# A change to a kernel

A Trainium2 kernel in raw Bass. Each change is traced through the code before it is run; then its result is given, and at the end why.

## The inputs

From the reference program:

~~~python
kernel_name = 'mk_cond_resid_d1_seqx_r2_8d1098'
_drawn_inputs = setup_inputs
def setup_inputs(seed: int=0):
    np.random.seed(seed)
    _w = jnp.asarray
    def _rec_inputs():
        import jax
        import jax.numpy as jnp
        _rk = jax.random.key(seed)
        x = -0.0003929 + 0.9999 * jax.random.normal(jax.random.fold_in(_rk, 1), (64, 128, 2048), jnp.float32)
        _lenS = 128 - jax.random.randint(jax.random.fold_in(_rk, 7), (64,), 0, max(1, 128 // 4) + 1, jnp.int32)
        _lenS2 = 128 - jax.random.randint(jax.random.fold_in(_rk, 8), (64,), 0, max(1, 128 // 4) + 1, jnp.int32)
        itok_B_8_3872 = jax.random.randint(jax.random.fold_in(_rk, 11), (64,), 8, 3873, jnp.int32)
        return (x, itok_B_8_3872)
    x, itok_B_8_3872 = _rec_inputs()
    def _L0_cond_setup():
        import math
        import jax, jax.numpy as jnp
        import numpy as np
        H, N, B, L = (128, 64, 16, 2048)
        DT_MIN, DT_MAX = (0.001, 0.1)
        def _get_kernel(log_dt, C, log_A_real, A_imag, length):
            Cc = C[..., 0] + 1j * C[..., 1]
            dt = jnp.exp(log_dt)
            A = -jnp.exp(log_A_real) + 1j * A_imag
            dtA = A * dt[:, None]
            P = dtA[:, :, None] * jnp.arange(length, dtype=jnp.float32)
            Cs = Cc * (jnp.exp(dtA) - 1.0) / A
            K = 2.0 * jnp.einsum('hn,hnl->hl', Cs, jnp.exp(P)).real
            return K
        key = jax.random.key(seed)
        ks = jax.random.split(key, 6)
        u = jax.random.normal(ks[0], (B, H, L), dtype=jnp.float32)
        length = jax.random.randint(ks[1], (B,), 0, L)
        log_dt = jax.random.uniform(ks[2], (H,), dtype=jnp.float32) * (math.log(DT_MAX) - math.log(DT_MIN)) + math.log(DT_MIN)
        C = jax.random.normal(ks[3], (H, N, 2), dtype=jnp.float32)
        log_A_real = jnp.log(0.5 * jnp.ones((H, N), dtype=jnp.float32))
        A_imag = math.pi * jnp.broadcast_to(jnp.arange(N, dtype=jnp.float32), (H, N))
        D = jax.random.normal(ks[4], (H,), dtype=jnp.float32)
        return {'u': u, 'length': length, 'log_dt': log_dt, 'C': C, 'log_A_real': log_A_real, 'A_imag': A_imag, 'D': D}
    _L0_cond_all = _L0_cond_setup()
    _L0_cond_in = {k: v for k, v in _L0_cond_all.items() if k in ('log_dt', 'C', 'log_A_real', 'A_imag', 'D')}
    del _L0_cond_all
    return {'x': x, 'itok_B_8_3872': itok_B_8_3872, 'L0_cond_log_dt': _L0_cond_in['log_dt'], 'L0_cond_C': _L0_cond_in['C'], 'L0_cond_log_A_real': _L0_cond_in['log_A_real'], 'L0_cond_A_imag': _L0_cond_in['A_imag'], 'L0_cond_D': _L0_cond_in['D']}
def setup_inputs(seed=0):
    import zlib
    import numpy as np
    out = dict(_drawn_inputs(seed))
    spreads = {'L0_cond_log_A_real': (-0.6931471824645996, 0.2)}
    factors = {}
    for name, (base, spread) in spreads.items():
        noise = np.random.default_rng([zlib.crc32(name.encode()), seed]).standard_normal(out[name].shape)
        drawn = base * np.exp(spread * noise) if base else spread * noise
        out[name] = jnp.asarray(drawn.astype(out[name].dtype))
    for name, factor in factors.items():
        out[name] = (out[name] * factor).astype(out[name].dtype)
    return out
~~~

## The kernel

This version passes the check below. Lines that stand in the diff are not repeated here, as marked.

~~~python
import math
from contextlib import ExitStack
import concourse.bass as bass
from concourse import mybir
ALU = mybir.AluOpType
ACT = mybir.ActivationFunctionType
F32 = mybir.dt.float32
F32R = mybir.dt.float32r
I32 = mybir.dt.int32
B, H, L, N = 64, 128, 2048, 64
P = 128
BLK = 128
CHUNK = 2 * BLK
HALF = L // 2
CPH = HALF // CHUNK
NC = 2 * CPH
SQ = 16
SLOTS = 6
GROUPS = H // SLOTS
KROW = 384
PAD = BLK - 1
POWERS = [2 ** k for k in range(11)]
NPOW = len(POWERS)
ZCOLS = [(1, 7), (2, 6), (3, 5), (5, 8)]
# ... lines 25 to 30 stand in the diff
        def sb(name, shape, dt=F32):
            return ctx.enter_context(nc.sbuf_tensor(name, shape, dt))
        def sem(name):
            return ctx.enter_context(nc.semaphore(name))
        krows = nc.dram_tensor("krows", [H, KROW], F32)
# ... lines 36 to 42 stand in the diff
        wide = sb("wide", [P, 3 * NPOW * N])
        em1 = sb("em1", [P, N])
        cs = sb("cs", [P, 8, N])
        nat = sb("nat", [P, NSPEC, P])
        spec = sb("spec", [P, NSPEC, H])
        ident = sb("ident", [P, P])
        dmask = sb("dmask", [P, N])
        W1 = sb("W1", [P, 2, H, SQ])
        W2 = sb("W2", [P, 2, H, SQ])
        B1 = sb("B1", [P, 1, H, SQ])
        B2 = sb("B2", [P, 1, H, SQ])
        q1 = sb("q1", [P, H * 8])
        q2 = sb("q2", [P, H * 8])
        q3 = sb("q3", [P, H * 8])
# ... lines 57 to 63 stand in the diff
        uhi = [[sb(f"uhi{i}{p}", [P, NC * B], F32R) for p in range(2)] for i in range(2)]
        ulo = [[sb(f"ulo{i}{p}", [P, NC * B], F32R) for p in range(2)] for i in range(2)]
        uod = [sb(f"uod{i}", [P, NC * B]) for i in range(2)]
        zhi = [sb(f"zhi{i}", [P, NC * B], F32R) for i in range(2)]
        zlo = [sb(f"zlo{i}", [P, NC * B], F32R) for i in range(2)]
        ehi = [sb(f"ehi{i}", [P, 2 * P], F32R) for i in range(2)]
        elo = [sb(f"elo{i}", [P, 2 * P], F32R) for i in range(2)]
        rot = [sb(f"rot{i}", [P, 12, N], F32R) for i in range(2)]
        tw1 = sb("tw1", [P, 2, SQ, SQ])
        tw2 = sb("tw2", [P, 2, SQ, SQ])
        pf = [sb(f"pf{i}", [P, 2, CHUNK]) for i in range(2)]
        fhi = [sb(f"fhi{i}", [P, CHUNK], F32R) for i in range(2)]
        flo = [sb(f"flo{i}", [P, CHUNK], F32R) for i in range(2)]
        traw = [sb(f"traw{i}", [P, CHUNK]) for i in range(2)]
        thi = [sb(f"thi{i}", [P, CHUNK], F32R) for i in range(2)]
        tlo = [sb(f"tlo{i}", [P, CHUNK], F32R) for i in range(2)]
        npn = NPOW * N
        def view(t, a=0):
            return t[:, a:a + npn].rearrange("p (k n) -> p k n", n=N)
        ta, tb, tc_, arg = q1[:, 0:npn], q2[:, 0:npn], q3[:, 0:npn], view(q4)
        mag, lre = view(xs[4]), view(xs[5])
        flatb = bsel[:].rearrange("p h i -> p (h i)")
# ... lines 86 to 92 stand in the diff
        xt = [bank("xt_even"), bank("xt_odd")]
# ... lines 94 to 99 stand in the diff
        s_dve = sem("s_dve")
        s_gp = sem("s_gp")
        s_ang = sem("s_ang")
        s_sin = sem("s_sin")
        s_lam = sem("s_lam")
        s_nata = sem("s_nata")
        s_nat = sem("s_nat")
# ... lines 107 to 113 stand in the diff
        s_k = sem("s_k")
        s_ksb = sem("s_ksb")
        s_gpa = sem("s_gpa")
        s_kz = sem("s_kz")
        s_kd = sem("s_kd")
        s_x = [sem(f"s_x{i}") for i in range(SLOTS)]
        s_out = [sem(f"s_out{i}") for i in range(SLOTS)]
        s_t = [sem(f"s_t{i}") for i in range(2)]
        s_tr = sem("s_tr")
        s_et = sem("s_et")
        s_in = sem("s_in")
        s_l = sem("s_l")
        s_intra = sem("s_intra")
        s_y = sem("s_y")
        s_uhi = [sem(f"s_uhi{p}") for p in range(2)]
        s_ulo = [sem(f"s_ulo{p}") for p in range(2)]
        s_uod = sem("s_uod")
        s_zhi = sem("s_zhi")
        s_zlo = sem("s_zlo")
        s_ehi = sem("s_ehi")
        s_elo = sem("s_elo")
        s_fhi = sem("s_fhi")
        s_flo = sem("s_flo")
        s_thi = sem("s_thi")
        s_tlo = sem("s_tlo")
        s_pred = sem("s_pred")
        s_pf = sem("s_pf")
        s_r = sem("s_r")
        x_v = x.rearrange("b h (m f t) -> h f b m t", f=2, t=CHUNK)
        o_v = out.rearrange("b h (m f t) -> h f b m t", f=2, t=CHUNK)
        def groups(eng, body):
            for j in range(SLOTS):
                body(0, j)
            with eng.Fori(1, GROUPS - 1) as g:
                for j in range(SLOTS):
# ... lines 149 to 154 stand in the diff
            return g + (j + d) // SLOTS, (j + d) % SLOTS
        def chan(g, j):
# ... lines 157 to 177 stand in the diff
        def _(sp):
            sp.dma_start(prm[:, 0:1], log_dt.rearrange("(h a) -> h a", a=1)).then_inc(s_prm, 16)
# ... lines 180 to 186 stand in the diff
                for f in range(2):
                    sp.dma_start(xs[j][f * B:(f + 1) * B, :].rearrange("p (m t) -> p m t", t=CHUNK),
                                 x_v[chan(g, j), f]).then_inc(s_x[j], 16)
            def store(g, j):
                for f in range(2):
                    sp.dma_start(o_v[chan(g, j), f],
                                 xs[j][f * B:(f + 1) * B, :].rearrange("p (m t) -> p m t", t=CHUNK)).then_inc(s_out[j], 16)
            def load_t(g, j):
                src = bass.AP(krows.ap().tensor, chan(g, j) * KROW, [[1, P], [1, CHUNK]])
                sp.dma_start(traw[j % 2][:], src).then_inc(s_t[j % 2], 16)
            for j in range(3):
# ... lines 198 to 204 stand in the diff
            sp.wait_ge(s_kz, 16)
            sp.wait_ge(s_kd, 16 * 8)
            for j in range(2):
                load_t(0, j)
            def slot(g, j):
                h = chan(g, j)
                if exists(g, j, 3):
                    if exists(g, j, -3):
                        sp.wait_ge(s_out[(j + 3) % SLOTS], 32 * on(g, j, 3)[0])
                    load_x(*on(g, j, 3))
                if exists(g, j, 2):
                    sp.wait_ge(s_intra, h + 1)
                    load_t(*on(g, j, 2))
                if exists(g, j, -1):
                    sp.wait_ge(s_pred, 2 * h)
                    store(*on(g, j, -1))
            groups(sp, slot)
            sp.wait_ge(s_pred, 2 * H)
            store((H - 1) // SLOTS, (H - 1) % SLOTS)
            for j in range(SLOTS):
                sp.wait_ge(s_out[j], 32 * len(range(j, H, SLOTS)))
        @block.gpsimd
        def _(pool):
            done = [0]
            def link(ins):
                done[0] += 1
                ins.then_inc(s_gp, 1)
                pool.wait_ge(s_gp, done[0])
            link(pool.memset(zpad[:], 0.0))
            link(pool.memset(ident[:], 0.0))
# ... lines 235 to 253 stand in the diff
                if exists(g, j, -2):
                    pool.wait_ge(s_et, h - 1)
                    pool.wait_ge(s_flo, h - 1)
                w1 = W1[:, :, h].unsqueeze(3).broadcast_to([P, 2, SQ, SQ])
                w2 = W2[:, :, h].unsqueeze(3).broadcast_to([P, 2, SQ, SQ])
                b1 = B1[:, 0, h].unsqueeze(1).unsqueeze(1).broadcast_to([P, 2, SQ, SQ])
                b2 = B2[:, 0, h].unsqueeze(1).unsqueeze(1).broadcast_to([P, 2, SQ, SQ])
                if exists(g, j, -1):
                    pool.wait_ge(s_pf, h)
                pool.tensor_tensor(tw1[:], w1, b1, ALU.mult).then_inc(s_gpa, 1)
                pool.tensor_tensor(tw2[:], w2, b2, ALU.mult).then_inc(s_gpa, 1)
                pool.wait_ge(s_gpa, 2 * h + 2)
                pool.tensor_tensor(pf[k][:], tw1[:].rearrange("p a b c -> p a (b c)"),
                                   tw2[:].rearrange("p a b c -> p a (b c)"), ALU.subtract).then_inc(s_pf, 1)
                if exists(g, j, -2):
                    pool.wait_ge(s_l, 3 * h - 3)
                pool.tensor_tensor(rot[k][:], dmask[:].unsqueeze(1).broadcast_to([P, 12, N]),
                                   RV[:, h].unsqueeze(2).broadcast_to([P, 12, N]), ALU.mult).then_inc(s_r, 1)
            groups(pool, channel)
        @block.scalar
# ... lines 274 to 279 stand in the diff
            act.activation(sh.rearrange("p k n -> p (k n)"), flat, ACT.Sin, scale=0.5).then_inc(s_sin, 1)
            act.wait_ge(s_lam, 1)
            for part in (slice(0, N), slice(N, 2 * N)):
                copy(nat[:, 0:16:2, part], lre[:, 0:8, :])
                ins = copy(nat[:, 1:16:2, part], lim[:, 0:8, :])
            ins.then_inc(s_nata, 1)
            for q in range((NSPEC + 3) // 4):
# ... lines 287 to 301 stand in the diff
            def e_high(g, j):
                act.wait_ge(s_et, chan(g, j) + 1)
                copy(ehi[j % 2][:], e_bank(j)).then_inc(s_ehi, 1)
            def f_high(g, j):
                act.wait_ge(s_pf, chan(g, j) + 1)
                if exists(g, j, -2):
                    act.wait_ge(s_y, 2 * chan(g, j) - 2)
                copy(fhi[j % 2][:], pf[j % 2][:, 1, ::-1]).then_inc(s_fhi, 1)
            def t_high(g, j):
                act.wait_ge(s_t[j % 2], 16 * (chan(g, 0) // 2 + j // 2 + 1))
                copy(thi[j % 2][:], traw[j % 2][:, ::-1]).then_inc(s_thi, 1)
            def z_high(g, j, level):
                h = chan(g, j)
                if level:
                    act.wait_ge(s_l, 3 * h + level)
                else:
                    act.wait_ge(s_in, h + 1)
                a, b = (B * c for c in ZCOLS[level])
                copy(zhi[j % 2][:, a:b], vb[j % 2][:, a:b]).then_inc(s_zhi, 1)
            def slot(g, j):
                one, two = on(g, j, 1), on(g, j, 2)
                has1, has2 = exists(g, j, 1), exists(g, j, 2)
                if has1:
                    f_high(*one)
                    x_odd(*one)
                    z_high(*one, 0)
                    t_high(*one)
                    z_high(*one, 1)
                if has2:
                    e_high(*two)
                if has1:
                    z_high(*one, 2)
                if has2:
                    x_high(*two, 0)
# ... lines 336 to 345 stand in the diff
        def _(dve):
            done = [0]
            def link(ins):
# ... lines 349 to 354 stand in the diff
            ROUND = 1.5 * 2.0 ** 23
            def exp(dst, src, n, minus1=None):
                k, r, q, i = ta[:, 0:n], tb[:, 0:n], tc_[:, 0:n], ti[:, 0:n]
                link(dve.tensor_scalar(r, src, -87.0, 87.0, ALU.max, ALU.min))
                link(dve.tensor_scalar(k, r, LOG2E, ROUND, ALU.mult, ALU.add))
                link(dve.tensor_scalar(k, k, ROUND, None, ALU.subtract))
                link(dve.scalar_tensor_tensor(out=r, in0=k, scalar=-LN2A, in1=r, op0=ALU.mult, op1=ALU.add))
                link(dve.scalar_tensor_tensor(out=r, in0=k, scalar=-LN2B, in1=r, op0=ALU.mult, op1=ALU.add))
                dve.tensor_scalar(i, k, 127.0, float(2 ** 23), ALU.add, ALU.mult)
                link(dve.tensor_scalar(q, r, 1.0 / math.factorial(7), None, ALU.mult))
                for d in range(6, 0, -1):
                    link(dve.scalar_tensor_tensor(out=q, in0=q, scalar=1.0 / math.factorial(d), in1=r,
                                                  op0=ALU.add, op1=ALU.mult))
                two_k = i.bitcast(F32)
                link(dve.scalar_tensor_tensor(out=dst, in0=q, scalar=1.0, in1=two_k, op0=ALU.add, op1=ALU.mult))
                if minus1 is not None:
                    m = minus1.shape[1]
# ... lines 372 to 384 stand in the diff
            c2 = round((2 * math.pi - c1) * 2 ** 21) / 2 ** 21
            c3 = 2 * math.pi - c1 - c2
            flat = ang.rearrange("p k n -> p (k n)")
            link(dve.tensor_scalar(ta, flat, 1.0 / (2 * math.pi), ROUND, ALU.mult, ALU.add))
            link(dve.tensor_scalar(ta, ta, ROUND, None, ALU.subtract))
            for c in (c1, c2, c3):
# ... lines 391 to 397 stand in the diff
            dve.tensor_tensor(lim.rearrange("p k n -> p (k n)"), m, f, ALU.mult)
            link(dve.tensor_tensor(ta, m, ta, ALU.mult))
            dve.tensor_tensor(lre.rearrange("p k n -> p (k n)"), m, ta, ALU.add).then_inc(s_lam, 1)
            dve.wait_ge(s_lam, 1)
            l1r, l1i, n1, n2, dn, t1, cr, ci = (cs[:, i, :] for i in range(8))
            ar, ai = ex0[:, 1:1 + N], aim[:]
            link(dve.tensor_tensor(l1r, em1[:], ta[:, 0:N], ALU.add))
            l1i = lim[:, 0, :]
            dve.tensor_tensor(dn, ar, ar, ALU.mult)
            link(dve.tensor_tensor(t1, ai, ai, ALU.mult))
            link(dve.tensor_tensor(dn, dn, t1, ALU.add))
            link(dve.reciprocal(dn, dn))
            dve.tensor_tensor(n1, l1i, ai, ALU.mult)
            link(dve.tensor_tensor(t1, l1r, ar, ALU.mult))
            link(dve.tensor_tensor(n1, n1, t1, ALU.subtract))
            dve.tensor_tensor(n2, l1r, ai, ALU.mult)
            link(dve.tensor_tensor(t1, l1i, ar, ALU.mult))
            link(dve.scalar_tensor_tensor(out=n2, in0=n2, scalar=-1.0, in1=t1, op0=ALU.mult, op1=ALU.subtract))
            link(dve.tensor_tensor(n1, n1, dn, ALU.mult))
            link(dve.tensor_tensor(n2, n2, dn, ALU.mult))
            c_re = cin[:].rearrange("p (n c) -> p c n", c=2)[:, 0, :]
            c_im = cin[:].rearrange("p (n c) -> p c n", c=2)[:, 1, :]
            dve.tensor_tensor(cr, c_re, n1, ALU.mult)
            link(dve.tensor_tensor(t1, c_im, n2, ALU.mult))
            link(dve.tensor_tensor(cr, cr, t1, ALU.subtract))
            dve.tensor_tensor(ci, c_re, n2, ALU.mult)
            link(dve.tensor_tensor(t1, c_im, n1, ALU.mult))
            link(dve.tensor_tensor(ci, ci, t1, ALU.add))
            re, im = slice(0, N), slice(N, 2 * N)
            def put(row, part, src, factor=1.0):
                return dve.tensor_scalar(nat[:, row, part], src, factor, None, ALU.mult)
            put(S_X1, re, lre[:, 0, :])
            put(S_X1, im, lim[:, 0, :])
            put(S_X2, re, lim[:, 0, :])
            put(S_X2, im, lre[:, 0, :], -1.0)
            put(S_Y1, re, cr, 2.0)
            put(S_Y1, im, ci, -2.0)
            put(S_Y2, re, ci, 2.0)
            put(S_Y2, im, cr, 2.0)
            for q in range(3):
                put(S_R + 2 * q, re, lre[:, 8 + q, :])
                put(S_R + 2 * q, im, lim[:, 8 + q, :], -1.0)
# ... lines 440 to 471 stand in the diff
            def f_low(g, j):
                dve.wait_ge(s_fhi, chan(g, j) + 1)
                less(flo[j % 2][:], pf[j % 2][:, 1, ::-1], fhi[j % 2][:]).then_inc(s_flo, 1)
            def t_low(g, j):
                dve.wait_ge(s_thi, chan(g, j) + 1)
                less(tlo[j % 2][:], traw[j % 2][:, ::-1], thi[j % 2][:]).then_inc(s_tlo, 1)
            def z_low(g, j, level):
                a, b = (B * c for c in ZCOLS[level])
                dve.wait_ge(s_zhi, 4 * chan(g, j) + level + 1)
                less(zlo[j % 2][:, a:b], vb[j % 2][:, a:b], zhi[j % 2][:, a:b]).then_inc(s_zlo, 1)
            def choose(g, j, part):
                a = part * 512
                dve.copy_predicated(xs[j][:, a:a + 512], mask[:, a:a + 512], yb[j % 2][part][:]).then_inc(s_pred, 1)
            def slot(g, j):
                h = chan(g, j)
                one, two, back = on(g, j, 1), on(g, j, 2), on(g, j, -1)
                has1, has2, hasb = exists(g, j, 1), exists(g, j, 2), exists(g, j, -1)
                if hasb:
                    dve.wait_ge(s_y, 2 * h)
                if has1:
                    f_low(*one)
                if hasb:
                    choose(*back, 0)
                if has1:
                    z_low(*one, 0)
                if hasb:
                    choose(*back, 1)
                if has1:
                    t_low(*one)
                    z_low(*one, 1)
                if has2:
                    e_low(*two)
                if has1:
                    z_low(*one, 2)
                if has2:
                    x_low(*two, 0)
                    x_low(*two, 1)
# ... lines 509 to 516 stand in the diff
                dve.wait_ge(s_y, 2 * H - 1 + part)
                choose((H - 1) // SLOTS, (H - 1) % SLOTS, part)
        @block.tensor
        def _(pe):
            pe.wait_ge(s_pool0, 1)
            pe.wait_ge(s_nata, 1)
            for q in range((NSPEC + 3) // 4):
                n = min(4, NSPEC - 4 * q)
                if q == 4:
                    pe.wait_ge(s_nat, 1)
# ... lines 527 to 543 stand in the diff
                    b = 2 * c + par
                    mm = pe.transpose(xt[par][:, c * P:(c + 1) * P], xs[j][:, b * BLK:(b + 1) * BLK], ident[:])
                mm.then_inc(s_tr, 1)
            def turn_e(g, j):
                pe.wait_ge(s_pf, chan(g, j) + 1)
                if exists(g, j, -3):
                    pe.wait_ge(s_pred, 2 * chan(g, j) - 4)
                pe.transpose(e_bank(j)[:, 0:P], pf[j % 2][:, 0, 0:P], ident[:])
                pe.transpose(e_bank(j)[:, P:2 * P], pf[j % 2][:, 0, P:2 * P], ident[:]).then_inc(s_et, 1)
            def three(o, a_hi, a_lo, b_hi, b_lo, start, stop):
                pe.matmul(o, a_hi, b_hi, start=start, stop=False, skip_group_check=True)
                pe.matmul(o, a_hi, b_lo, start=False, stop=False, skip_group_check=True)
                return pe.matmul(o, a_lo, b_hi, start=False, stop=stop, skip_group_check=True)
            def chunk_sums(g, j):
                h, k = chan(g, j), j % 2
                cols = slice(0, (NC - 1) * B)
                pe.wait_ge(s_elo, h + 1)
                if exists(g, j, -2):
                    pe.wait_ge(s_zlo, 4 * h - 4)
                for par in range(2):
                    pe.wait_ge(s_ulo[par], h + 1)
                    e = slice(par * P, (par + 1) * P)
                    mm = three(vb[k][:, B:NC * B], ehi[k][:, e], elo[k][:, e], uhi[k][par][:, cols],
                               ulo[k][par][:, cols], par == 0, False)
                mm.then_inc(s_in, 1)
            def hop(g, j, level):
                h, k = chan(g, j), j % 2
                if level == 0:
                    pe.wait_ge(s_r, h + 1)
                pe.wait_ge(s_zlo, 4 * h + level + 1)
                a, b, by = HOPS[level]
                w = [rot[k][:, 4 * level + 2 * i:4 * level + 2 * i + 2, :].rearrange("p c n -> p (c n)")
                     for i in range(2)]
                cols = slice(B * a, B * b)
                three(vb[k][:, B * (a + by):B * (b + by)], w[0], w[1], zhi[k][:, cols], zlo[k][:, cols], False,
                      level == 2).then_inc(s_l, 1)
            def y_cols(g, j, c):
                return yb[j % 2][c // 2][:, (c % 2) * CHUNK:(c % 2 + 1) * CHUNK]
            def toep_even(g, j, c):
                k, b = j % 2, slice(c * P, (c + 1) * P)
                if c == 0:
                    pe.wait_ge(s_tlo, chan(g, j) + 1)
                    if exists(g, j, -2):
                        pe.wait_ge(s_pred, 2 * chan(g, j) - 2)
                three(y_cols(g, j, c), uhi[k][0][:, b], ulo[k][0][:, b], thi[k][:], tlo[k][:], c % 2 == 0, False)
            def toep_odd(g, j, c):
                k, b = j % 2, slice(c * P, (c + 1) * P)
                if c == 0:
                    pe.wait_ge(s_uod, chan(g, j) + 1)
                mm = pe.matmul(y_cols(g, j, c)[:, BLK:2 * BLK], uod[k][:, b], traw[k][:, :BLK - 1:-1], start=False,
                               stop=False, skip_group_check=True)
                if c == CPH - 1:
                    mm.then_inc(s_intra, 1)
            def from_state(g, j, c):
                k, b = j % 2, slice(c * P, (c + 1) * P)
                if c == 0:
                    pe.wait_ge(s_flo, chan(g, j) + 1)
                    pe.wait_ge(s_zlo, 4 * chan(g, j) + 4)
                mm = three(y_cols(g, j, c), zhi[k][:, b], zlo[k][:, b], fhi[k][:], flo[k][:], False, c % 2 == 1)
                if c % 2:
                    mm.then_inc(s_y, 1)
            def slot(g, j):
                here, one, two = (g, j), on(g, j, 1), on(g, j, 2)
                has0, has1, has2 = exists(g, j, 0), exists(g, j, 1), exists(g, j, 2)
                if has1:
                    chunk_sums(*one)
                if has0:
                    toep_even(*here, 0)
                    toep_odd(*here, 0)
                    toep_even(*here, 1)
                    toep_odd(*here, 1)
                    toep_even(*here, 2)
                if has1:
                    hop(*one, 0)
                if has0:
                    toep_odd(*here, 2)
                    toep_even(*here, 3)
                    toep_odd(*here, 3)
                if has2:
                    turn_e(*two)
                    turn_x(*two, 0)
                if has1:
                    hop(*one, 1)
                if has2:
                    turn_x(*two, 1)
                if has0:
                    from_state(*here, 0)
                    from_state(*here, 1)
                if has1:
                    hop(*one, 2)
# ... lines 634 to 643 stand in the diff
def kernel(**inputs):
    import numpy as _np
    import concourse.bacc as _bacc
    from concourse import mybir as _mybir
    from concourse.bass_utils import run_bass_kernel_spmd as _run
    nc = _bacc.Bacc("TRN2", target_bir_lowering=False, num_devices=1)
    arrays, args = {}, []
    for name in _INS:
        a = _np.ascontiguousarray(inputs[name])
        arrays[f"in_{name}_dram"] = a
        args.append(nc.dram_tensor(f"in_{name}_dram", a.shape, _mybir.dt.from_np(a.dtype), kind="ExternalInput").ap())
    out = nc.dram_tensor("out_0_dram", inputs["x"].shape, _mybir.dt.float32, kind="ExternalOutput").ap()
    s4d_kernel(nc, *args, out)
    r = _run(nc, [arrays], core_ids=[0])
    return r.results[0]["out_0_dram"]
~~~

## The check

Each version is built for the chip and then run in the instruction-level simulator with its race detector on. The run must end, and the outputs must be finite and agree with the reference within bounds. A version can fail by a data race, a semaphore race, a deadlock, NaN or inf, wrong values, a read of memory that it has not written, or a refusal by the build. The simulator fills memory that was never written with NaN and refuses most reads of bytes that still belong to an earlier tile.

## Change 1, to the kernel above

~~~diff
--- before.py
+++ after.py
@@ -25,6 +25,7 @@
 HOPS = [(1, 7, 1), (1, 6, 2), (0, 4, 4)]
 S_X1, S_X2, S_Y1, S_Y2, S_R = 16, 17, 18, 19, 20
 NSPEC = 26
+XSPLIT = 32
 def s4d_kernel(nc, x, length, log_dt, C, log_A_real, A_imag, D, out):
     ctx = ExitStack()
     with ctx:
@@ -36,7 +37,8 @@
         prm = sb("prm", [P, 1 + N])
         cin = sb("cin", [P, 2 * N])
         aim = sb("aim", [P, N])
-        drow = sb("drow", [1, H])
+        dall = sb("dall", [P, H])
+        dsel = sb("dsel", [P, 1])
         ilen = sb("ilen", [P, 1], I32)
         flen = sb("flen", [P, 1])
         ex0 = sb("ex0", [P, 1 + N])
@@ -57,7 +59,6 @@
         q4 = sb("q4", [P, H * 8])
         RV = sb("RV", [P, H, 12])
         bsel = sb("bsel", [P, H, SQ])
-        onei = sb("onei", [1, 8, SQ])
         zpad = sb("zpad", [P, PAD + 2])
         mask = sb("mask", [P, HALF], I32)
         xs = [sb(f"xs{i}", [P, HALF]) for i in range(SLOTS)]
@@ -86,7 +87,6 @@
         sn, sh = view(flatb), view(flatb, npn)
         ang, lim = view(wide), view(wide, npn)
         ti = wide[:, 2 * npn:3 * npn].bitcast(I32)
-        dexp = wide[0:1, 0:H * SQ].rearrange("p (h i) -> p h i", i=SQ)
         ksb = nat[:, 0:SQ, :]
         def bank(name):
             return ctx.enter_context(nc.psum_tensor(name, [P, 512], F32))
@@ -94,6 +94,8 @@
         vb = [bank(f"v{i}") for i in range(2)]
         yb = [[bank(f"y{i}{k}") for k in range(2)] for i in range(2)]
         pro = [xt[0], xt[1], vb[0], vb[1], yb[0][0], yb[0][1], yb[1][0]]
+        mexp = q4[:, 0:6 * N]
+        kbank = [vb[0], vb[1], yb[0][0], yb[1][0]]
         s_prm = sem("s_prm")
         s_len = sem("s_len")
         s_pool0 = sem("s_pool0")
@@ -107,7 +109,10 @@
         s_turn = sem("s_turn")
         s_spec = sem("s_spec")
         s_btab = sem("s_btab")
-        s_dexp = sem("s_dexp")
+        s_xtab = sem("s_xtab")
+        s_rhi = sem("s_rhi")
+        s_kfin = sem("s_kfin")
+        s_xini = sem("s_xini")
         s_ytab = sem("s_ytab")
         s_bsel = sem("s_bsel")
         s_tabs = sem("s_tabs")
@@ -149,6 +154,7 @@
                     body(g, j)
             for h in range((GROUPS - 1) * SLOTS, H):
                 body(h // SLOTS, h % SLOTS)
+        rvl = RV[:].rearrange("p h (q l c) -> p q l c h", q=3, l=2)
         def e_bank(j):
             return yb[(j + 1) % 2][1][:, 0:2 * P]
         def on(g, j, d):
@@ -157,21 +163,21 @@
             return g * SLOTS + j
         def exists(g, j, d):
             return not isinstance(g, int) or 0 <= chan(g, j) + d < H
-        def double(eng, link, t1, t2, part, first, ua, ub):
+        def double(eng, link, t1, t2, part, first, ua, ub, lo=0, hi=H):
             m = 1
             for k in range(4):
-                c = spec[:, 2 * (first + k), :].unsqueeze(2).broadcast_to([P, H, m])
-                s = spec[:, 2 * (first + k) + 1, :].unsqueeze(2).broadcast_to([P, H, m])
+                c = spec[:, 2 * (first + k), lo:hi].unsqueeze(2).broadcast_to([P, hi - lo, m])
+                s = spec[:, 2 * (first + k) + 1, lo:hi].unsqueeze(2).broadcast_to([P, hi - lo, m])
                 old = slice(SQ - m, SQ)
                 new = slice(SQ - 2 * m, SQ - m)
-                a = ua[:, 0:H * m].rearrange("p (h m) -> p h m", m=m)
-                b = ub[:, 0:H * m].rearrange("p (h m) -> p h m", m=m)
-                eng.tensor_tensor(a, t1[:, part, :, old], c, ALU.mult)
-                link(eng.tensor_tensor(b, t2[:, part, :, old], s, ALU.mult))
-                link(eng.tensor_tensor(t1[:, part, :, new], a, b, ALU.subtract))
-                eng.tensor_tensor(a, t2[:, part, :, old], c, ALU.mult)
-                link(eng.tensor_tensor(b, t1[:, part, :, old], s, ALU.mult))
-                link(eng.tensor_tensor(t2[:, part, :, new], a, b, ALU.add))
+                a = ua[:, 0:(hi - lo) * m].rearrange("p (h m) -> p h m", m=m)
+                b = ub[:, 0:(hi - lo) * m].rearrange("p (h m) -> p h m", m=m)
+                eng.tensor_tensor(a, t1[:, part, lo:hi, old], c, ALU.mult)
+                link(eng.tensor_tensor(b, t2[:, part, lo:hi, old], s, ALU.mult))
+                link(eng.tensor_tensor(t1[:, part, lo:hi, new], a, b, ALU.subtract))
+                eng.tensor_tensor(a, t2[:, part, lo:hi, old], c, ALU.mult)
+                link(eng.tensor_tensor(b, t1[:, part, lo:hi, old], s, ALU.mult))
+                link(eng.tensor_tensor(t2[:, part, lo:hi, new], a, b, ALU.add))
                 m *= 2
         block = ctx.enter_context(nc.Block())
         @block.sync
@@ -180,7 +186,7 @@
             sp.dma_start(prm[:, 1:1 + N], log_A_real).then_inc(s_prm, 16)
             sp.dma_start(cin[:], C.rearrange("h n c -> h (n c)")).then_inc(s_prm, 16)
             sp.dma_start(aim[:], A_imag).then_inc(s_prm, 16)
-            sp.dma_start(drow[:], D.rearrange("(a h) -> a h", a=1)).then_inc(s_prm, 16)
+            sp.dma_start(dall[:], D.rearrange("(a h) -> a h", a=1).broadcast_to([P, H])).then_inc(s_len, 16)
             for f in range(2):
                 sp.dma_start(ilen[f * B:(f + 1) * B, :], length.rearrange("(b a) -> b a", a=1)).then_inc(s_len, 16)
             def load_x(g, j):
@@ -198,7 +204,7 @@
                 load_x(0, j)
             sp.wait_ge(s_pool0, 1)
             sp.dma_start(krows.ap()[:, CHUNK:CHUNK + PAD], zpad[:, 0:PAD]).then_inc(s_kz, 16)
-            sp.wait_ge(s_ksb, 4)
+            sp.wait_ge(s_kfin, 1)
             for c in range(8):
                 dst = bass.AP(krows.ap().tensor, c * KROW, [[SQ, SQ], [8 * KROW, SQ], [1, SQ]])
                 sp.dma_start(dst, ksb[c * SQ:(c + 1) * SQ, :, c * SQ:(c + 1) * SQ]).then_inc(s_kd, 16)
@@ -235,19 +241,20 @@
             link(pool.affine_select(out=ident[:], in_=ident[:], compare_op=ALU.not_equal, fill=1.0, base=0,
                                     pattern=[[-1, P]], channel_multiplier=1))
             link(pool.tensor_tensor(dmask[:], ident[:, 0:N], ident[:, N:2 * N], ALU.add))
-            link(pool.memset(onei[:], 0.0))
-            link(pool.memset(onei[:, :, SQ - 1:SQ], 1.0))
             link(pool.iota(mask[0:B, :], pattern=[[2 * CHUNK, CPH], [1, CHUNK]], base=0, channel_multiplier=0))
             link(pool.iota(mask[B:P, :], pattern=[[2 * CHUNK, CPH], [1, CHUNK]], base=CHUNK, channel_multiplier=0))
             pool.memset(B1[:, 0, :, SQ - 1:SQ], 1.0)
             pool.memset(B2[:, 0, :, SQ - 1:SQ], 0.0).then_inc(s_pool0, 1)
             pool.wait_ge(s_pool0, 1)
-            pool.wait_ge(s_spec, 7)
+            pool.wait_ge(s_spec, 2)
             double(pool, link, B1, B2, 0, 0, q3, q4)
             pool.drain().then_inc(s_btab, 1)
-            link(pool.memset(dexp, 0.0))
-            pool.wait_ge(s_prm, 16 * 5)
-            pool.tensor_scalar(dexp[:, :, SQ - 1], drow[:], 1.0, None, ALU.add).then_inc(s_dexp, 1)
+            pool.wait_ge(s_xini, 1)
+            double(pool, link, W1, W2, 0, 4, q3, q4, 0, XSPLIT)
+            pool.wait_ge(s_rhi, 3)
+            for q in range(3):
+                link(pool.tensor_tensor(rvl[:, q, 1], spec[:, S_R + 2 * q:S_R + 2 * q + 2, :], rvl[:, q, 0],
+                                        ALU.subtract))
             pool.wait_ge(s_tabs, 1)
             def channel(g, j):
                 h, k = chan(g, j), j % 2
@@ -274,6 +281,9 @@
         def _(act):
             def copy(dst, src):
                 return act.activation(dst, src, ACT.Copy)
+            def x_high(g, j, par):
+                act.wait_ge(s_tr, 2 * chan(g, j) + 1 + par)
+                copy(uhi[j % 2][par][:], xt[par][:]).then_inc(s_uhi[par], 1)
             act.wait_ge(s_ang, 1)
             flat = ang.rearrange("p k n -> p (k n)")
             act.activation(sn.rearrange("p k n -> p (k n)"), flat, ACT.Sin)
@@ -287,15 +297,16 @@
                 n = min(4, NSPEC - 4 * q)
                 act.wait_ge(s_turn, q + 1)
                 copy(spec[:, 4 * q:4 * q + n, :].rearrange("p a h -> p (a h)"), pro[q][:, 0:n * P]).then_inc(s_spec, 1)
+            for q in range(3):
+                copy(rvl[:, q, 0].bitcast(F32R), spec[:, S_R + 2 * q:S_R + 2 * q + 2, :]).then_inc(s_rhi, 1)
+            x_high(0, 0, 0)
+            x_high(0, 0, 1)
             act.wait_ge(s_btab, 1)
             copy(bsel[0:N], B1[0:N, 0]).then_inc(s_bsel, 1)
             copy(bsel[N:P], B2[N:P, 0]).then_inc(s_bsel, 1)
             for q in range(4):
                 act.wait_ge(s_k, q + 1)
-                copy(ksb[:, 4 * q:4 * q + 4, :].rearrange("p a h -> p (a h)"), pro[q][:]).then_inc(s_ksb, 1)
-            def x_high(g, j, par):
-                act.wait_ge(s_tr, 2 * chan(g, j) + 1 + par)
-                copy(uhi[j % 2][par][:], xt[par][:]).then_inc(s_uhi[par], 1)
+                copy(ksb[:, 4 * q:4 * q + 4, :].rearrange("p a h -> p (a h)"), kbank[q][:]).then_inc(s_ksb, 1)
             def x_odd(g, j):
                 act.wait_ge(s_ulo[1], chan(g, j) + 1)
                 copy(uod[j % 2][:], xt[1][:]).then_inc(s_uod, 1)
@@ -336,10 +347,7 @@
                     x_high(*two, 1)
                 if has1:
                     z_high(*one, 3)
-            act.wait_ge(s_ksb, 4)
             e_high(0, 0)
-            x_high(0, 0, 0)
-            x_high(0, 0, 1)
             slot(-1, SLOTS - 1)
             groups(act, slot)
         @block.vector
@@ -349,6 +357,11 @@
                 done[0] += 1
                 ins.then_inc(s_dve, 1)
                 dve.wait_ge(s_dve, done[0])
+            def less(dst, src, high):
+                return dve.tensor_tensor(dst, src, high.bitcast(F32), ALU.subtract)
+            def x_low(g, j, par):
+                dve.wait_ge(s_uhi[par], chan(g, j) + 1)
+                less(ulo[j % 2][par][:], xt[par][:], uhi[j % 2][par][:]).then_inc(s_ulo[par], 1)
             LOG2E = 1.0 / math.log(2.0)
             LN2A = 0.693359375
             LN2B = math.log(2.0) - LN2A
@@ -372,13 +385,14 @@
                     link(dve.tensor_tensor(q[:, 0:m], q[:, 0:m], two_k[:, 0:m], ALU.mult))
                     link(dve.scalar_tensor_tensor(out=minus1, in0=two_k[:, 0:m], scalar=-1.0, in1=q[:, 0:m],
                                                   op0=ALU.add, op1=ALU.add))
-            dve.wait_ge(s_prm, 16 * 5)
+            dve.wait_ge(s_prm, 16 * 4)
             exp(ex0[:], prm[:], 1 + N)
             dt = ex0[:, 0:1]
             link(dve.tensor_scalar(arg[:, 0, :], ex0[:, 1:1 + N], dt, -1.0, ALU.mult, ALU.mult))
             link(dve.tensor_scalar(ang[:, 0, :], aim[:], dt, None, ALU.mult))
+            for k in range(1, 6):
+                dve.tensor_scalar(arg[:, k, :], arg[:, 0, :], float(POWERS[2 * k]), None, ALU.mult)
             for k in range(1, NPOW):
-                dve.tensor_scalar(arg[:, k, :], arg[:, 0, :], float(POWERS[k]), None, ALU.mult)
                 ins = dve.tensor_scalar(ang[:, k, :], ang[:, 0, :], float(POWERS[k]), None, ALU.mult)
             link(ins)
             c1 = 6.28125
@@ -391,7 +405,10 @@
                 link(dve.scalar_tensor_tensor(out=flat, in0=ta, scalar=-c, in1=flat, op0=ALU.mult, op1=ALU.add))
             link(dve.tensor_scalar(flat, flat, 3.1415925, -3.1415925, ALU.min, ALU.max))
             dve.tensor_copy(cs[:, 0, 0:1], ex0[:, 0:1]).then_inc(s_ang, 1)
-            exp(mag.rearrange("p k n -> p (k n)"), arg.rearrange("p k n -> p (k n)"), NPOW * N, em1[:])
+            exp(mexp, arg[:, 0:6, :].rearrange("p k n -> p (k n)"), 6 * N, em1[:])
+            dve.tensor_copy(mag[:, 0:NPOW:2, :], mexp.rearrange("p (k n) -> p k n", n=N))
+            link(dve.tensor_tensor(mag[:, 1:NPOW:2, :], mexp[:, 0:5 * N].rearrange("p (k n) -> p k n", n=N),
+                                   mexp[:, 0:5 * N].rearrange("p (k n) -> p k n", n=N), ALU.mult))
             dve.wait_ge(s_sin, 1)
             m, s, f = (t.rearrange("p k n -> p (k n)") for t in (mag, sh, sn))
             link(dve.scalar_tensor_tensor(out=ta, in0=s, scalar=-2.0, in1=s, op0=ALU.mult, op1=ALU.mult))
@@ -440,32 +457,30 @@
                 put(S_R + 2 * q + 1, re, lim[:, 8 + q, :])
                 ins = put(S_R + 2 * q + 1, im, lre[:, 8 + q, :])
             ins.then_inc(s_nat, 1)
-            dve.wait_ge(s_len, 32)
-            link(dve.tensor_copy(flen[:], ilen[:]))
-            dve.wait_ge(s_pool0, 1)
-            link(dve.tensor_scalar(mask[:], mask[:], flen[:, 0:1], None, ALU.is_lt))
+            dve.wait_ge(s_spec, 5)
+            dve.tensor_copy(W1[:, 1, :, SQ - 1], spec[:, S_Y1, :])
+            dve.tensor_copy(W2[:, 1, :, SQ - 1], spec[:, S_Y2, :])
+            dve.tensor_copy(W1[:, 0, :, SQ - 1], spec[:, S_X1, :])
+            dve.tensor_copy(W2[:, 0, :, SQ - 1], spec[:, S_X2, :]).then_inc(s_xini, 1)
+            dve.wait_ge(s_xini, 1)
+            double(dve, link, W1, W2, 1, 4, q1, q2)
+            dve.engine_nop().then_inc(s_ytab, 1)
+            x_low(0, 0, 0)
+            x_low(0, 0, 1)
             for k in range(2):
                 dve.memset(zhi[k][:, 0:B].bitcast(F32), 0.0)
                 dve.memset(zlo[k][:, 0:B].bitcast(F32), 0.0)
-            dve.wait_ge(s_spec, 7)
-            dve.tensor_copy(W1[:, 1, :, SQ - 1], spec[:, S_Y1, :])
-            dve.tensor_copy(W2[:, 1, :, SQ - 1], spec[:, S_Y2, :])
-            dve.tensor_copy(W1[:, 0, :, SQ - 1], spec[:, S_X1, :])
-            link(dve.tensor_copy(W2[:, 0, :, SQ - 1], spec[:, S_X2, :]))
-            double(dve, link, W1, W2, 1, 4, q1, q2)
-            dve.tensor_copy(cs[:, 0, 0:1], ex0[:, 0:1]).then_inc(s_ytab, 1)
-            double(dve, link, W1, W2, 0, 4, q1, q2)
-            rv = RV[:].rearrange("p h (q l c) -> p q l c h", q=3, l=2)
-            for q in range(3):
-                link(dve.tensor_copy(rv[:, q, 0].bitcast(F32R), spec[:, S_R + 2 * q:S_R + 2 * q + 2, :]))
-                link(dve.tensor_tensor(rv[:, q, 1], spec[:, S_R + 2 * q:S_R + 2 * q + 2, :], rv[:, q, 0],
-                                       ALU.subtract))
-            dve.tensor_copy(cs[:, 0, 0:1], ex0[:, 0:1]).then_inc(s_tabs, 1)
-            def less(dst, src, high):
-                return dve.tensor_tensor(dst, src, high.bitcast(F32), ALU.subtract)
-            def x_low(g, j, par):
-                dve.wait_ge(s_uhi[par], chan(g, j) + 1)
-                less(ulo[j % 2][par][:], xt[par][:], uhi[j % 2][par][:]).then_inc(s_ulo[par], 1)
+            double(dve, link, W1, W2, 0, 4, q1, q2, XSPLIT, H)
+            dve.engine_nop().then_inc(s_tabs, 1)
+            dve.wait_ge(s_len, 48)
+            dve.wait_ge(s_pool0, 1)
+            dve.tensor_copy(flen[:], ilen[:])
+            link(dve.tensor_reduce(dsel[:], ident[:, SQ - 1:P:SQ], mybir.AxisListType.X, ALU.add))
+            link(dve.tensor_scalar(dall[:], dall[:], 1.0, dsel[:, 0:1], ALU.add, ALU.mult))
+            k0 = ksb.rearrange("p g (c i) -> p g c i", i=SQ)[:, :, :, SQ - 1]
+            dve.wait_ge(s_ksb, 4)
+            dve.tensor_tensor(k0, k0, dall[:].rearrange("p (g c) -> p g c", c=8), ALU.add).then_inc(s_kfin, 1)
+            link(dve.tensor_scalar(mask[:], mask[:], flen[:, 0:1], None, ALU.is_lt))
             def e_low(g, j):
                 dve.wait_ge(s_ehi, chan(g, j) + 1)
                 less(elo[j % 2][:], e_bank(j), ehi[j % 2][:]).then_inc(s_elo, 1)
@@ -509,8 +524,6 @@
                 if has1:
                     z_low(*one, 3)
             e_low(0, 0)
-            x_low(0, 0, 0)
-            x_low(0, 0, 1)
             slot(-1, SLOTS - 1)
             groups(dve, slot)
             for part in range(2):
@@ -527,17 +540,6 @@
                 for r in range(n):
                     mm = pe.transpose(pro[q][:, r * P:(r + 1) * P], nat[:, 4 * q + r, :], ident[:])
                 mm.then_inc(s_turn, 1)
-            pe.wait_ge(s_spec, 7)
-            pe.wait_ge(s_bsel, 2)
-            pe.wait_ge(s_dexp, 1)
-            pe.wait_ge(s_ytab, 1)
-            for g in range(H // 8):
-                o = pro[g // 4][:, (g % 4) * P:(g % 4 + 1) * P]
-                pe.matmul(o, W1[:, 1, 8 * g:8 * g + 8, :].rearrange("p c i -> p (c i)"), bsel[:, 8 * g:8 * g + 8, :].rearrange("p c i -> p (c i)"), start=True, stop=False)
-                mm = pe.matmul(o, onei[:].rearrange("p c i -> p (c i)"),
-                               dexp[:, 8 * g:8 * g + 8, :].rearrange("p c i -> p (c i)"), start=False, stop=True)
-                if g % 4 == 3:
-                    mm.then_inc(s_k, 1)
             def turn_x(g, j, par):
                 pe.wait_ge(s_x[j], 32 * (g + 1))
                 for c in range(CPH):
@@ -634,10 +636,19 @@
                 if has0:
                     from_state(*here, 2)
                     from_state(*here, 3)
-            pe.wait_ge(s_ksb, 4)
-            turn_e(0, 0)
+            pe.wait_ge(s_spec, 7)
             turn_x(0, 0, 0)
             turn_x(0, 0, 1)
+            pe.wait_ge(s_bsel, 2)
+            pe.wait_ge(s_ytab, 1)
+            for g in range(H // 8):
+                mm = pe.matmul(kbank[g // 4][:, (g % 4) * P:(g % 4 + 1) * P],
+                               W1[:, 1, 8 * g:8 * g + 8, :].rearrange("p c i -> p (c i)"),
+                               bsel[:, 8 * g:8 * g + 8, :].rearrange("p c i -> p (c i)"), start=True, stop=True)
+                if g % 4 == 3:
+                    mm.then_inc(s_k, 1)
+            turn_e(0, 0)
+            pe.wait_ge(s_ksb, 4)
             slot(-1, SLOTS - 1)
             groups(pe, slot)
 _INS = ['x', 'itok_B_8_3872', 'L0_cond_log_dt', 'L0_cond_C', 'L0_cond_log_A_real', 'L0_cond_A_imag', 'L0_cond_D']
~~~

### Trace

1. The hunks, in order.
- `XSPLIT = 32` is added.
- `drow` goes; `dall` [P, H] and `dsel` [P, 1] arrive. `onei` and `dexp` go. Growth is about zero.
- `mexp = q4[:, 0:6 * N]`, `kbank` = vb0, vb1, yb00, yb10. Semaphores `s_xtab`, `s_rhi`, `s_kfin`, `s_xini`; `s_dexp` goes.
- `rvl` is a view of `RV`. `double` takes a range `lo:hi`.
- Sync: D is broadcast into `dall` on `s_len`; `krows` waits for `s_kfin`.
- Pool: B tables start at `s_spec` 2; W part 0, channels 0..31, then the low parts of `RV`.
- Scalar: copies into `rvl[:, q, 0]`, early `x_high(0,0,*)`, `ksb` from `kbank`.
- Vector: six exponentials and squares, W tables from `s_spec` 5, D added into `ksb`, early `x_low(0,0,*)`.
- Tensor: early `turn_x`, one matmul per kernel group, waits moved.

2. DMA counts. `s_prm` now has four DMAs (log_dt, log_A_real, C, A_imag), so it reaches 64, and Vector waits `16 * 4`. `s_len` has D plus two `ilen` loads, 48, and Vector waits 48. Both waits ask for the full total, so partial increments cannot satisfy them.

3. Exponentials. `arg[:, k]` for k = 0..5 is scaled by `POWERS[2k]` = 1, 4, 16, 64, 256, 1024. Does writing `mexp` destroy `arg`, which shares `q4`? `src` is read only by the first instruction of `exp`, which is linked; `dst` is written many links later. The `minus1` branch uses `q` and `two_k`. Even rows 0..10 take six results, odd rows 1..9 take five squares, which double the exponent as required. The even copy carries no link but precedes one. The values are right.

4. Scratch shared with Pool. `double(pool, link, B1, B2, 0, 0, q3, q4)` starts after `s_spec` 2. That follows `s_turn` 2, which follows `s_nata`, which follows `s_lam`. Before `s_lam` Vector has linked the reads of `mexp`, and `tc_` (`q3`) is used only inside `exp`. Later Vector uses `ta` = `q1`. Pool's scratch is free. `sn` in `bsel` has also been read before `s_lam`.

5. Spec rows. B needs rows 0..7, that is `s_spec` 2. W needs rows 8..15 and 16..19, that is `s_spec` 5. Pool reads W initial values after `s_xini`, which follows `s_spec` 5. Pool writes `W1[:, 0, 0:32]`, Vector writes `W1[:, 0, 32:128]` and part 1; these are disjoint, and the scratches are `q3`/`q4` against `q1`/`q2`. Pool waits `s_tabs` before `channel`.

6. The new Scalar copies. The lines are:
`copy(spec[:, 4 * q:4 * q + n, :]..., pro[q]...).then_inc(s_spec, 1)` for q = 0..6, then
`copy(rvl[:, q, 0].bitcast(F32R), spec[:, S_R + 2 * q:S_R + 2 * q + 2, :]).then_inc(s_rhi, 1)`.
Trip q = 5 writes spec rows 20..23; trip q = 6 writes rows 24 and 25. The `rvl` copies read 20..21, 22..23 and 24..25. Scalar therefore reads what Scalar wrote one to three instructions earlier. Is there a wait between? The waits in the spec loop are `s_turn` 1..7, which come from Tensor transposes. Tensor's transposes wait for `s_pool0`, `s_nata` and `s_nat`, none of which follows a Scalar spec copy of q = 5 or 6. There is no `act.wait_ge(s_spec, 7)` before the `rvl` copies. So no semaphore covers the writes of rows 20..25.

7. Does queue order close it? The Trainium skill calls ScalarE's queue strict FIFO, which is issue order. On VectorE it states that the pipeline drain does not make a same-engine read-after-write safe, and records stale reads, including a ScalarE accumulator output used as the next op's `scale` operand. It gives no completion guarantee to ScalarE. In the old code these reads were on Vector behind `dve.wait_ge(s_spec, 7)`, a cross-engine wait; moving them to Scalar dropped it. Vector and Pool elsewhere put `link` or a wait (`pool.wait_ge(s_gpa, 2 * h + 2)`) at every such dependency. The pair stays unordered.

8. Pool's low parts. `pool.wait_ge(s_rhi, 3)` covers the three high parts. Reading spec rows 20..25 there is ordered only through `s_rhi` on later Scalar instructions, which complete after the spec copies in the same queue. That holds no additional fault beyond step 6.

9. Early channel 0. Tensor waits `s_spec` 7 before writing `xt[0]` and `xt[1]`, formerly `pro[0]` and `pro[1]`. Scalar `x_high` waits `s_tr` 1 and 2; Vector `x_low` waits `s_uhi`. Each parity is a separate bank, and each bank has one user at a time. `x_odd(0,0)` later waits `s_ulo[1]`.

10. Kernel matmuls. `kbank` banks had their spec copies finished at `s_spec` 7. W part 1 is covered by `s_ytab`, whose `engine_nop` follows a link, and `bsel` by `s_bsel` 2. `turn_e(0,0)` writes yb11, which is not in `kbank`. `chunk_sums` and other bank users come after `s_ksb` 4.

11. The D term. `ident[:, 15:128:16]` sums to 1 on partitions with p mod 16 = 15. `k0` is column 15 of each 16 block, shape [P, 16, 8], matched by `dall` as (g c). The old `onei` and `dexp` product added D + 1 at the same places. `flen` is unlinked but followed by links before `mask` reads it. `s_kfin` then lets Sync store `ksb`.

12. Deadlock. Scalar reaches `x_high(0,0)`, which needs Tensor's `turn_x`, which needs only `s_spec` 7 and `s_x[0]`. Vector's `x_low` needs that. Pool's `s_btab` needs only `s_spec` 2. Vector's `s_tabs` precedes its wait on `s_ksb`, so Pool, then `turn_e`, can go on. No cycle appears.

13. Weighing. Counts, banks, scratch and arithmetic close. One access remains open: the Scalar copies into `rvl` read spec rows 20..25 written by Scalar with no wait. Row pair 24..25, and the pair 20..21 directly after the last spec copies, lie inside the same short run of instructions. The forecast is a data race on `spec`, early in the prologue. The doubt is whether the detector treats in-order Scalar accesses as ordered.

Verdict before the run: it fails with a data race (chance of passing: 35 in 100).

### Result

The version failed with a data race.

~~~text
RaceCondition: Single-core race (core 0)
READ(spec) without proper synchronization with prior op WRITE(spec) which is Activation instruction #12, but this READ is only synchronized with Activation instructions through #6.
Prior Instruction I-866 : ACT Activation wait:S[s_turn]>=6 out=[dt.float32@spec_set+2560:[[3328, 128], [1, 512]]] in=[dt.float32@y01_set:[[512, 128], [1, 512]], 0, 1, 0] func=ActivationFunctionType.Copy  update:S[s_spec]++1
Current Instruction I-869 : ACT Activation out=[dt.float32r@RV_set:[[1536, 128], [1, 2], [12, 128]]] in=[dt.float32@spec_set+2560:[[3328, 128], [1, 256]], 0, 1, 0] func=ActivationFunctionType.Copy  update:S[s_rhi]++1
~~~

## Trying a fix

Steps 6 and 7 found it: I-866, Activation #12, is trip q = 5 of the `spec` loop, and I-869 is the first `rvl` copy, reading offset 2560 = 20 * 128, unwaited. Scalar must wait for all seven `s_spec` increments; trip q = 6 needs it too.

~~~diff
--- before.py
+++ after.py
@@ -299,4 +299,6 @@
                 copy(spec[:, 4 * q:4 * q + n, :].rearrange("p a h -> p (a h)"), pro[q][:, 0:n * P]).then_inc(s_spec, 1)
             for q in range(3):
+                if q == 0:
+                    act.wait_ge(s_spec, 7)
                 copy(rvl[:, q, 0].bitcast(F32R), spec[:, S_R + 2 * q:S_R + 2 * q + 2, :]).then_inc(s_rhi, 1)
             x_high(0, 0, 0)
~~~

The wait asks for the full total of `s_spec`, so rows 20 to 25 are complete before any `rvl` copy reads them. All seven increments come from earlier Scalar copies, so no cycle can arise. `s_rhi` then carries that order to Pool's reads of `spec`. No space is added. The remaining risk is a fault in later new code that this race hid, such as the in-place add into `ksb` or the early `x_high`; their waits close on recount. Chance of passing: 86 in 100.

The patched version passed the check.

The run confirms that the `s_spec` wait removes the race and that no second fault fails the check; it was not made on a chip. The patch cures the fault and keeps every part of the change. Its `if q == 0:` wait asks for 7, while the first two copies read only rows 20 to 23 and would need 6.

## Why change 1 failed

Deciding rule: from the message, program order on Scalar does not synchronize a read with an earlier write; a wait or an explicit drain must. Before the change these copies ran on Vector behind `dve.wait_ge(s_spec, 7)`.

Chip harm is unclear: the Trainium skill gives ScalarE a strict FIFO, but its stale-read measurements on close pairs mainly concern Vector, where one intervening op removed the staleness. In the reported pair one copy lies between write and read; in the other two pairs, rows 22..23 and 24..25, two copies do.

The trace in hindsight. The forecast was right, and steps 6 and 7 decided it.

Step 6 is wrong in "one to three instructions earlier": rows 20..21 are read two instructions after their write, rows 22..23 and 24..25 three after.

Step 13's doubt, "whether the detector treats in-order Scalar accesses as ordered", is settled: it does not. The patched version shows that, in the simulator, the remaining counts, scratch sharing and early channel 0 cause no failure.

To carry over. When a read moves to the engine that wrote the data, check whether the old cross-engine wait moved with it; Scalar reading `spec` after its own copies still needed a wait on `s_spec`.
